# A change to a kernel

A Trainium2 kernel in raw Bass. Each change is traced through the code before it is run; then its result is given, and at the end why.

## The kernel

This version passes the check below. Parts that the changes do not touch are left out, as marked.

~~~python
import concourse.bass as bass
from concourse import mybir
from contextlib import ExitStack
FP = mybir.dt.float32
BF = mybir.dt.bfloat16
I32 = mybir.dt.int32
I16 = mybir.dt.int16
ALU = mybir.AluOpType
ACT = mybir.ActivationFunctionType
AX = mybir.AxisListType
P = 128
F = 16
GT = 104
CT = 4
HT = GT // 2
QN = GT // CT
HQ = QN // 2
PW = 16
DW = 20
KT = 25
KS = 5
C1 = 148
MAGIC = 12582912.0
ONE = 1
OUTSIDE = 1 << 20
W_SLO, W_DLO, W_DST, W_DROW, W_SRC, W_DHI, W_A2, W_A8 = 0, 1, 2, 3, 4, 5, 6, 8
class Shapes:
    def __init__(self, n_nodes, n_edges):
        self.n = n_nodes
        self.e = n_edges
        self.nb = -(-n_nodes // P)
        self.npad = self.nb * P
        self.last = n_nodes - (self.nb - 1) * P
        self.j = n_edges // P
# ... lines 35 to 40 stand in the diff
        n[0] += 1
        ins.then_inc(sem, 1)
        eng.wait_ge(sem, base + n[0])
        return n[0]
    step.count = n
    return step
def start_at_one(eng, *sems):
    for s in sems:
        eng.sem_inc(s, ONE)
def bc(ap, axis, shape):
    return ap.unsqueeze(axis).to_broadcast(shape)
# ... lines 52 to 57 stand in the diff
    a8_v = io["edge_attr_8"].rearrange("(p j) c -> p (j c)", p=P)
    with nc.cleanup_on_exit(), ExitStack() as ctx:
        def sb(name, shape, dt):
            return ctx.enter_context(nc.sbuf_tensor(name, shape, dt))
        def sem(name):
            return nc.alloc_semaphore("su_" + name)
# ... lines 64 to 75 stand in the diff
        before = sb("before", [P, 2, P + 1], FP)
        tri = sb("tri", [P, P], FP)
        ones = sb("ones", [P, P], FP)
        tno = sb("tile_no", [P, G], FP)
        nblk = sb("blocks_before_tile", [P, G], FP)
        tcol = sb("tile_col", [P, G], I32)
        fs = sb("fill_src", [P, GT * PW], FP)
        fd = sb("fill_dst", [P, HT * DW], FP)
        a2 = sb("a2_in", [P, KS, KT * 2], FP)
        a8 = sb("a8_in", [P, KS, KT * 8], FP)
        rows = sb("rows", [P, KS, KT, PW], FP)
        idx = sb("row_idx", [P, KS, KT], I32)
        ps_tot = ctx.enter_context(nc.psum_tensor("ps_tot", [P, 512], FP))
        ps_pre = ctx.enter_context(nc.psum_tensor("ps_pre", [P, 512], FP))
        s_key = [sem("key_src"), sem("key_dst")]
        s_fillc = sem("fill_const")
        s_tcol, s_tcolst = sem("tile_col"), sem("tile_col_stored")
        s_filled = sem("filled")
        s_const = sem("const")
        s_sum = sem("sums")
        s_dve = sem("dve_chain")
        s_cl = sem("count_loop")
        s_cla = sem("count_loop_act")
        s_prep = sem("keys_split")
# ... lines 100 to 105 stand in the diff
        s_puta = [sem(f"words_act{s}") for s in range(KS)]
        s_sent = [sem(f"rows_sent{s}") for s in range(KS)]
        s_free = [sem(f"rows_free{s}") for s in range(KS)]
        with nc.Block() as block:
            @block.sync
            def _(sp):
                sp.dma_start(key[0][:, :], src_v).then_inc(s_key[0], 16)
                sp.dma_start(key[1][:, :], dst_v).then_inc(s_key[1], 16)
                sp.wait_ge(s_fillc, 4)
                sp.dma_start(dr["S"].rearrange("(p g r) w -> p g (r w)", p=P, r=GT),
# ... lines 116 to 131 stand in the diff
                gp.memset(fd[:, :], 0.0).then_inc(s_fillc, 1)
                gp.wait_ge(s_fillc, 2)
                fs_w = fs[:, :].rearrange("p (r w) -> p r w", w=PW)
                gp.memset(fs_w[:, :, W_SLO:W_DLO + 1], -1.0)
                gp.memset(fs_w.bitcast(I32)[:, :, W_DROW:W_DROW + 1], OUTSIDE).then_inc(s_fillc, 1)
                gp.memset(fd[:, :].rearrange("p (r w) -> p r w", w=DW)[:, :, F:F + 1], -1.0).then_inc(s_fillc, 1)
                gp.iota(cst["iota"][:, :], pattern=[[1, P]], base=0, channel_multiplier=0,
                        allow_small_or_imprecise_dtypes=True)
                gp.iota(tno[:, :], pattern=[[GT, G]], base=0, channel_multiplier=1,
                        allow_small_or_imprecise_dtypes=True)
                gp.memset(ones[:, :], 1.0)
                gp.memset(cst["ident"][:, :], 0.0)
                gp.memset(before[:, :, :], 0.0).then_inc(s_const, 1)
                gp.wait_ge(s_const, 1)
                gp.affine_select(out=cst["ident"][:, :], in_=cst["ident"][:, :], compare_op=ALU.not_equal, fill=1.0,
                                 base=0, pattern=[[-1, P]], channel_multiplier=1)
                gp.affine_select(out=tri[:, :], in_=ones[:, :], compare_op=ALU.is_gt, fill=0.0,
                                 base=0, pattern=[[1, P]], channel_multiplier=-1).then_inc(s_const, 1)
                gp.wait_ge(s_filled, 32)
                start_at_one(gp, *s_free)
                with gp.Fori(0, n_it) as i:
                    for s in range(KS):
                        gp.wait_ge(s_put[s], i + 1)
                        gp.wait_ge(s_puta[s], i * 2 + 2 + ONE)
                        gp.sem_inc(s_begun, 1)
                        for k in range(KT):
                            gp.indirect_dma_start(
                                out=dr["S"], out_offset=bass.IndirectOffsetOnAxis(ap=idx[:, s, k:k + 1], axis=0),
                                in_=rows[:, s, k, :], in_offset=None).then_inc(s_sent[s], 16)
                        for done in ([s - 1] if s else []) + ([s] if s == KS - 1 else []):
                            gp.wait_ge(s_sent[done], (i + 1) * (16 * KT))
                            gp.sem_inc(s_free[done], 1)
            @block.tensor
            def _(pe):
                pe.wait_ge(s_const, 2)
                pe.wait_ge(s_cl, NE)
                pe.wait_ge(s_cla, 2 * NE)
                nc.tensor.matmul(ps_tot[:, 0:2 * NE], ones[:, :], cnt[:, :], start=True, stop=True)
                nc.tensor.matmul(ps_pre[:, 0:2 * NE], tri[:, :], cnt[:, :], start=True, stop=True).then_inc(s_sum, 1)
            @block.scalar
            def _(act):
                act.wait_ge(s_prep, 1)
                with act.Fori(0, NE) as b:
                    loop = counter(act, s_cla, b * 2)
                    loop(act.activation(slot[0], blk[1][:, :], ACT.Abs, bias=cst["iota"][:, bass.ds(b, 1)], scale=-1.0))
# ... lines 177 to 193 stand in the diff
                        act.activation(rows[:, s, :, W_A2:W_A2 + 2],
# ... lines 195 to 200 stand in the diff
                step(nc.vector.memset(base[:, :], 0.0))
                tmp = mask[:, :].bitcast(I32)
                for o in range(2):
                    dve.wait_ge(s_key[o], 16)
                    step(nc.vector.tensor_scalar(tmp, key[o][:, :], 7, None, ALU.arith_shift_right))
                    step(nc.vector.tensor_copy(blk[o][:, :], tmp))
                    step(nc.vector.tensor_scalar(tmp, key[o][:, :], P - 1, None, ALU.bitwise_and))
                    step(nc.vector.tensor_copy(low[o][:, :], tmp))
                dve.wait_ge(s_const, 2)
                dve.sem_inc(s_prep, 1)
                with dve.Fori(0, NE) as b:
                    loop = counter(dve, s_cl, b)
                    loop(nc.vector.tensor_scalar(scan[:, :], blk[0][:, :], cst["iota"][:, bass.ds(b, 1)], 0.0,
                                                 ALU.is_equal, ALU.add, accum_out=cnt[:, bass.ds(b, 1)]))
                dve.wait_ge(s_sum, 1)
                step(nc.vector.tensor_scalar(tiles[:, :], ps_tot[:, 0:2 * NE], (P - 1) / 2, 1.0 / P, ALU.add, ALU.mult))
                step(nc.vector.tensor_scalar(tiles[:, :], tiles[:, :], MAGIC, -MAGIC, ALU.add, ALU.add))
                for o in range(2):
                    part = tiles[:, o * NE:o * NE + NB]
                    step(nc.vector.tensor_tensor_scan(before[:, o, 1:NB + 1], part, part, 0.0, ALU.add, ALU.max))
                    step(nc.vector.scalar_tensor_tensor(out=base[:, o * NE:o * NE + NB], in0=before[:, o, 0:NB],
# ... lines 222 to 265 stand in the diff
                        r = rows[:, s, :, :]
                        ri = r.bitcast(I32)
                        def col(x):
                            return x[:, bass.ds(at, KT)].unsqueeze(2)
# ... lines 270 to 279 stand in the diff
        xc = ctx.enter_context(nc.sbuf_tensor("xc" + tag, [P, P * F], FP))
        sq = ctx.enter_context(nc.sbuf_tensor("sq" + tag, [P, P * F], FP))
        st = ctx.enter_context(nc.sbuf_tensor("st" + tag, [P, 4, P], FP))
        s_x = nc.alloc_semaphore("nx" + tag)
        s_c = nc.alloc_semaphore("nc" + tag)
        s_v = nc.alloc_semaphore("nv" + tag)
        s_r = nc.alloc_semaphore("nr" + tag)
        s_z = nc.alloc_semaphore("nz" + tag)
        x3, c3, q3, h3 = (v[0:NB, :].rearrange("p (l f) -> p l f", f=F) for v in (x, xc, sq, h))
        with nc.Block() as block:
            if io is not None:
                @block.gpsimd
                def _(gp):
                    gp.memset(x[:, :], 0.0).then_inc(s_z, 1)
                @block.sync
                def _(sp):
                    sp.wait_ge(s_z, 1)
                    full = sh.nb - 1
                    sp.dma_start(x[0:full, :], io["x"][0:full * P, :].rearrange("(b l) f -> b (l f)", l=P)).then_inc(s_x, 16)
                    sp.dma_start(x[full:NB, 0:sh.last * F],
                                 io["x"][full * P:sh.n, :].rearrange("(b l) f -> b (l f)", b=1)).then_inc(s_x, 16)
            @block.vector
            def _(dve):
                if io is not None:
                    dve.wait_ge(s_x, 32)
                step = counter(dve, s_c)
                full = [NB, P, F]
                step(nc.vector.tensor_reduce(st[0:NB, 0, :], x3, AX.X, ALU.add))
                step(nc.vector.tensor_scalar(st[0:NB, 0, :], st[0:NB, 0, :], 1.0 / F, None, ALU.mult))
                step(nc.vector.tensor_tensor(c3, x3, bc(st[0:NB, 0, :], 2, full), ALU.subtract))
                step(nc.vector.tensor_tensor(q3, c3, c3, ALU.mult))
                step(nc.vector.tensor_reduce(st[0:NB, 1, :], q3, AX.X, ALU.add))
                nc.vector.tensor_scalar(st[0:NB, 1, :], st[0:NB, 1, :], 1.0 / F, 1e-5, ALU.mult, ALU.add).then_inc(s_v, 1)
                dve.wait_ge(s_r, 1)
                step(nc.vector.reciprocal(st[0:NB, 3, :], st[0:NB, 2, :]))
                step(nc.vector.tensor_tensor(c3, c3, bc(st[0:NB, 3, :], 2, full), ALU.mult))
                step(nc.vector.tensor_scalar(h3, c3, 0.0, None, ALU.max))
            @block.scalar
            def _(act):
                act.wait_ge(s_v, 1)
                act.activation(st[0:NB, 2, :], st[0:NB, 1, :], ACT.Sqrt).then_inc(s_r, 1)
def node_matmul(nc, sh, tag, src, weights, C, cst, mode, out, extra=None):
    NB = sh.nb
# ... lines 323 to 327 left out
    with nc.cleanup_on_exit(), ExitStack() as ctx:
        def sb(name, shape, dt=FP):
            return ctx.enter_context(nc.sbuf_tensor(name + tag, shape, dt))
        def sem(name):
            return nc.alloc_semaphore(f"nm_{name}{tag}")
# ... lines 333 to 336 left out
        tp = [ctx.enter_context(nc.psum_tensor(f"tp{q}{tag}", [P, 512], FP)) for q in range(2)]
        pp = [ctx.enter_context(nc.psum_tensor(f"pp{k}{tag}", [P, 512], FP)) for k in range(n_pc)]
# ... lines 339 to 345 left out
        with nc.Block() as block:
            @block.gpsimd
            def _(gp):
# ... lines 349 to 351 left out
            def _(sp):
                sp.wait_ge(s_z, 1)
                for k in range(L):
                    at = 0
                    for w in weights:
                        c = w.shape[1]
                        sp.dma_start(wbd[F * k:F * k + F, k * C + at:k * C + at + c], w).then_inc(s_w, 16)
                        at += c
                if mode == "table":
                    start_at_one(sp, *s_st)
                    y = out.rearrange("(b l) c -> b (l c)", l=P)
                    with sp.Fori(0, P // L // 2) as i:
                        for q in range(2):
                            for k in range(n_pc):
                                sp.wait_ge(s_out[k], i * 2 + (q + 1) + ONE)
                            sp.sem_inc(s_begun, 1)
                            if extra is not None:
                                sp.wait_ge(s_ex, i * 4 + (2 * q + 2))
                            sp.dma_start(y[:, bass.ds((i * 2 + q) * (L * CW), L * CW)],
# ... lines 371 to 374 left out
            def _(pe):
                pe.wait_ge(s_w, 16 * L * len(weights))
                start_at_one(pe, *s_tp)
                with pe.Fori(0, P // L // 2) as i:
                    for q in range(2):
                        pe.wait_ge(s_hs[q], i + 1)
                        nc.tensor.transpose(tp[q][:, 0:NB], hs[0:NB, q, :], cst["ident"][0:NB, 0:NB]).then_inc(s_tp[q], 1)
# ... lines 382 to 387 left out
            def _(act):
# ... lines 389 to 391 left out
                with act.Fori(0, P // L // 2) as i:
                    for q in range(2):
                        act.wait_ge(s_tp[q], i + ONE)
                        act.activation(hs[0:NB, q, :], src[0:NB, bass.ds((i * 2 + q) * (L * F), L * F)],
# ... lines 396 to 406 left out
            def _(dve):
                dve.wait_ge(s_pad, 1)
                start_at_one(dve, *s_out[1::2], *([] if on_act else s_out[0::2]))
                with dve.Fori(0, P // L // 2) as i:
                    for q in range(2):
# ... lines 412 to 414 left out
                        for k in range(1 if on_act else 0, n_pc, 2 if on_act else 1):
# ... lines 416 to 418 left out
                            part = (slice(0, NB), q, slice(k * lp, (k + 1) * lp))
                            if mode == "table" and extra is None:
                                nc.vector.tensor_copy(stage[0:NB, q, k * lp:(k + 1) * lp, 0:C], prod).then_inc(s_out[k], 1)
                            elif mode == "table":
                                nc.vector.tensor_tensor(stage[0:NB, q, k * lp:(k + 1) * lp, 0:C], prod,
                                                        bc(extra["bias"][0:NB, :], 1, [NB, lp, C]), ALU.add).then_inc(s_out[k], 1)
                            elif mode == "copy":
                                nc.vector.tensor_scalar(out[0:NB, bass.ds(lo * F, lp * F)], pp[k][0:NB, 0:wid], extra, None,
                                                        ALU.mult).then_inc(s_out[k], 1)
                            elif mode == "final":
                                nc.vector.scalar_tensor_tensor(out=out[0:NB, bass.ds(lo * F, lp * F)], in0=pp[k][0:NB, 0:wid],
                                                               scalar=extra, in1=out[0:NB, bass.ds(lo * F, lp * F)],
                                                               op0=ALU.mult, op1=ALU.add).then_inc(s_out[k], 1)
                            else:
                                ag = extra[0:NB, bass.ds(lo * F, lp * F)].rearrange("p (l c) -> p l c", c=F)
                                st4 = stage[0:NB, q, k * lp:(k + 1) * lp, :].rearrange("p l (c o) -> p l c o", o=F)
                                nc.vector.tensor_tensor(st4, pp[k][0:NB, 0:wid].rearrange("p (l c o) -> p l c o", c=F, o=F),
                                                        bc(ag, 3, [NB, lp, F, F]), ALU.mult).then_inc(s_ch, 1)
                                dve.wait_ge(s_ch, n * n_pc + (k + 1))
                                nc.vector.tensor_reduce(
                                    out[0:NB, bass.ds(lo * F, lp * F)].rearrange("p (l c) -> p l c", c=F),
                                    stage[0:NB, q, k * lp:(k + 1) * lp, :].rearrange("p l (c o) -> p l o c", o=F),
                                    AX.X, ALU.add).then_inc(s_out[k], 1)
                        if mode == "table" and extra is not None:
                            nc.vector.tensor_copy(stage[0:NB, q, :, C:C + F],
                                                  src[0:NB, bass.ds(n * (L * F), L * F)].rearrange("p (l f) -> p l f", f=F)
                                                  ).then_inc(s_ex, 1)
                            nc.vector.tensor_copy(stage[0:NB, q, :, C + F:C + F + 1],
                                                  extra["dinv"][0:NB, bass.ds(n * L, L)].unsqueeze(2)).then_inc(s_ex, 1)
def edge_phase(nc, sh, layer, io, dr, cst, table, hist=None):
    G, NB = sh.g, sh.nb
    C = table.shape[1]
    M = F + 1 if layer == 0 else F
    tag = f"_L{layer}"
    with nc.cleanup_on_exit(), ExitStack() as ctx:
        def sb(name, shape, dt=FP):
            return ctx.enter_context(nc.sbuf_tensor(name + tag, shape, dt))
        def pb(name):
            return ctx.enter_context(nc.psum_tensor(name + tag, [P, 512], FP))
        def sem(name):
            return nc.alloc_semaphore(f"{name}{tag}")
# ... lines 460 to 462 left out
        payi = pay[:, :, :, :].bitcast(I32)
# ... lines 464 to 491 left out
        def half(i, hf):
            return dr["S"][bass.ds(i * (GT * P), GT * P), :].rearrange("(p t) w -> p t w", t=GT)[:, hf * HT:(hf + 1) * HT, :]
        with nc.Block() as block:
            @block.scalar
            def _(act):
# ... lines 497 to 501 left out
                with act.Fori(0, G) as i:
                    for q in range(QN):
                        s, m = q % 2, q // 2
                        if layer == 3:
                            act.wait_ge(s_pre[s], i * HQ + (m + 1) + ONE)
                            act.wait_ge(s_sc[s], i * HQ + m + ONE)
                            act.activation(msg[:, s, :, :], pre[:, s, :, :], ACT.Silu,
                                           scale=float(1.0 / (F * 8) ** 0.5)).then_inc(s_msg[s], 1)
# ... lines 510 to 521 left out
            def _(gp):
                def gather(i, q):
# ... lines 524 to 527 left out
                    gp.sem_inc(s_begun, 1)
                    hf, t0 = q // HQ, (q % HQ) * CT
                    for k in range(CT):
                        gp.indirect_dma_start(
                            out=rows[:, s, k, :], out_offset=None, in_=table,
                            in_offset=bass.IndirectOffsetOnAxis(ap=payi[:, hf, t0 + k, W_DST:W_DST + 1], axis=0)
# ... lines 534 to 539 left out
                with gp.Fori(0, G) as i:
# ... lines 541 to 545 left out
            def _(sp):
                start_at_one(sp, *s_st)
                with sp.Fori(0, G) as i:
                    for q in range(QN):
                        s, m = q % 2, q // 2
                        sp.wait_ge(s_ev[s], i * HQ + (m + 1) + ONE)
                        sums = dr["P"][bass.ds(i * GT + q * CT, CT), 0:M * P].rearrange("t (f l) -> f t l", l=P)
# ... lines 553 to 556 left out
            def _(pe):
# ... lines 558 to 561 left out
                with pe.Fori(0, G) as i:
# ... lines 563 to 580 left out
            def _(dve):
# ... lines 582 to 585 left out
                iota = cst["iota"]
                with dve.Fori(0, G) as i:
                    step = counter(dve, s_ch, i * (QN * per_chunk))
                    bstep = counter(dve, s_basis_ch, i * 10)
                    for q in range(QN):
                        s, m = q % 2, q // 2
                        hf, t0 = q // HQ, (q % HQ) * CT
                        turn = i * HQ + m
                        if q % HQ == 0:
                            dve.wait_ge(s_pay[hf], i * 16 + 16)
                            if layer == 0:
                                ph = pay[:, hf, :, W_A2:W_A2 + 2]
                                sh4 = [P, HT, 2, 4]
                                bstep(nc.vector.tensor_tensor(hat[:, :, :, :], bc(ph, 3, sh4),
                                                              cen[:, :].unsqueeze(1).unsqueeze(1).to_broadcast(sh4), ALU.subtract))
                                flat = hat[:, :, :, :].rearrange("p t a u -> p (t a u)")
                                bstep(nc.vector.scalar_tensor_tensor(out=flat, in0=flat, scalar=-1.0, in1=flat,
                                                                     op0=ALU.mult, op1=ALU.max))
                                bstep(nc.vector.tensor_scalar(flat, flat, -1.5, 1.0, ALU.mult, ALU.add))
                                bstep(nc.vector.tensor_scalar(hat[:, :, :, :], hat[:, :, :, :], 0.0, None, ALU.max))
                                bstep(nc.vector.tensor_tensor(
                                    basis[:, hf, :, :].rearrange("p t (u v) -> p t u v", v=4),
                                    bc(hat[:, :, 0, :], 3, [P, HT, 4, 4]), bc(hat[:, :, 1, :], 2, [P, HT, 4, 4]), ALU.mult))
                        dve.wait_ge(s_sc[s], turn + ONE)
                        here = pay[:, hf, t0:t0 + CT, :]
                        nc.vector.tensor_tensor(hot[:, s, :, :], bc(iota[:, :], 1, [P, CT, P]),
                                                here[:, :, W_SLO:W_SLO + 1].to_broadcast([P, CT, P]),
                                                ALU.is_equal).then_inc(s_hot[s], 1)
                        if layer == 0:
                            dve.wait_ge(s_hd[s], turn + ONE)
                            nc.vector.tensor_tensor(hlo[:, s, :, :], bc(iota[:, :], 1, [P, CT, P]),
                                                    here[:, :, W_DLO:W_DLO + 1].to_broadcast([P, CT, P]),
                                                    ALU.is_equal).then_inc(s_hh[s], 1)
                            nc.vector.tensor_tensor(hhi[:, s, :, :], bc(iota[:, 0:NB], 1, [P, CT, NB]),
                                                    here[:, :, W_DHI:W_DHI + 1].to_broadcast([P, CT, NB]),
                                                    ALU.is_equal).then_inc(s_hh[s], 1)
                        dve.wait_ge(s_gat[s], (turn + 1) * (16 * CT))
                        got = rows[:, s, :, :]
                        if layer == 0:
                            ba = basis[:, hf, t0:t0 + CT, :]
                            ins = nc.vector.tensor_tensor(
                                prod[:, :, :].rearrange("p t (k o) -> p t k o", o=F),
                                got.rearrange("p t (k o) -> p t k o", o=F), bc(ba, 3, [P, CT, F, F]), ALU.mult)
                            ins.then_inc(s_taken[s], 1)
                            dve.wait_ge(s_taken[s], turn + 1 + ONE)
                            nc.vector.tensor_reduce(msg[:, s, :, 0:F], prod[:, :, :].rearrange("p t (k o) -> p t o k", o=F),
                                                    AX.X, ALU.add).then_inc(s_msg[s], 1)
                            dve.wait_ge(s_msg[s], turn + 1 + ONE)
                        else:
                            a8 = here[:, :, W_A8:W_A8 + 8]
                            step(nc.vector.tensor_tensor(
                                prod[:, :, :].rearrange("p t (k o) -> p t k o", o=F),
                                got[:, :, 0:128].rearrange("p t (k o) -> p t k o", o=F), bc(a8, 3, [P, CT, 8, F]), ALU.mult))
                            red = prod[:, :, :].rearrange("p t (k o) -> p t o k", o=F)
                            if layer == 2:
                                step(nc.vector.tensor_reduce(pre[:, s, :, :], red, AX.X, ALU.add))
                                nc.vector.tensor_tensor(msg[:, s, :, :], pre[:, s, :, :], got[:, :, 128:144],
                                                        ALU.add).then_inc(s_msg[s], 1)
                                dve.wait_ge(s_msg[s], turn + 1 + ONE)
                            else:
                                dve.wait_ge(s_msg[s], turn + ONE)
                                nc.vector.tensor_reduce(pre[:, s, :, :], red, AX.X, ALU.add).then_inc(s_pre[s], 1)
                                dve.wait_ge(s_pre[s], turn + 1 + ONE)
                    if layer != 0:
                        assert step.count[0] == QN * per_chunk, step.count
# ... lines 651 to 653 left out
def sheaf_phase(nc, sh, io, dr, cst, table):
    G, NB = sh.g, sh.nb
    C = table.shape[1]
    CU = 9 * F + 1
    with nc.cleanup_on_exit(), ExitStack() as ctx:
        def sb(name, shape, dt=FP):
            return ctx.enter_context(nc.sbuf_tensor(name + "_L1", shape, dt))
        def pb(name, banks=1):
            return ctx.enter_context(nc.psum_tensor(name + "_L1", [P, 512 * banks], FP))
        def sem(name):
            return nc.alloc_semaphore(f"{name}_L1")
# ... lines 665 to 667 left out
        cols = sb("tile_cols", [1, sh.t + 2 * CT], I32)
        pay = sb("pay", [P, 2, HT, PW])
        payi = pay[:, :, :, :].bitcast(I32)
# ... lines 671 to 697 left out
        def half(i, hf):
            return dr["S"][bass.ds(i * (GT * P), GT * P), :].rearrange("(p t) w -> p t w", t=GT)[:, hf * HT:(hf + 1) * HT, :]
        def ahead(i, q, by):
            return (i, q + by) if q + by < QN else (i + 1, q + by - QN)
        with nc.Block() as block:
            @block.scalar
            def _(act):
# ... lines 705 to 710 left out
                def relu_hidden(n):
                    act.wait_ge(s_hidT, n + 1)
                    act.activation(hidT[:, :], ps_t[:, :], ACT.Relu).then_inc(s_hidTc, 1)
# ... lines 714 to 716 left out
                with act.Fori(0, G) as i:
# ... lines 718 to 734 left out
            def _(gp):
                def gather(i, q):
# ... lines 737 to 740 left out
                    gp.sem_inc(s_begun, 1)
                    hf, t0 = q // HQ, (q % HQ) * CT
                    for k in range(CT):
                        gp.indirect_dma_start(
                            out=rows[:, s, k, :], out_offset=None, in_=table,
                            in_offset=bass.IndirectOffsetOnAxis(ap=payi[:, hf, t0 + k, W_DST:W_DST + 1], axis=0)
                        ).then_inc(s_gat[s], 16)
                gp.memset(cols[:, :], 0).then_inc(s_colz, 1)
# ... lines 749 to 752 left out
                with gp.Fori(0, G) as i:
                    for q in range(QN):
# ... lines 755 to 758 left out
                        gp.sem_inc(s_begun, 1)
                        for k in range(CT):
                            gp.indirect_dma_start(
                                out=dr["D"], out_offset=bass.IndirectOffsetOnAxis(
                                    ap=payi[:, hf, t0 + k, W_DROW:W_DROW + 1], axis=0),
                                in_=dst[:, s, k, :], in_offset=None, bounds_check=sh.t * P - 1,
                                oob_is_err=False).then_inc(s_dsent[s], 16)
                        for d in ([q - 1] if q else []) + ([q] if q == QN - 1 else []):
                            gp.wait_ge(s_dsent[d % 2], (i * HQ + (d // 2 + 1)) * (16 * CT))
                            gp.sem_inc(s_dfree[d % 2], 1)
# ... lines 769 to 771 left out
            def _(sp):
# ... lines 773 to 775 left out
                sp.dma_start(cols[:, 0:sh.t], dr["cols"]).then_inc(s_tbl, 16)
# ... lines 777 to 781 left out
                with sp.Fori(0, G) as i:
                    for q in range(QN):
                        s, m = q % 2, q // 2
                        sp.wait_ge(s_ev[s], i * HQ + (m + 1) + ONE)
                        sums = dr["P"][bass.ds(i * GT + q * CT, CT), 0:F * P].rearrange("t (f l) -> f t l", l=P)
# ... lines 787 to 790 left out
            def _(pe):
# ... lines 792 to 795 left out
                def turn_one_hots(i, q):
                    s, m = q % 2, q // 2
                    n = i * QN + q
                    pe.load(regs, cols[0:1, bass.ds(n * CT, CT)])
                    at = [pe.snap(r, min_val=0, max_val=(NB - 1) * C) for r in regs]
                    pe.wait_ge(s_hot[s], i * HQ + (m + 1))
                    pe.wait_ge(s_hotTc, n + ONE)
                    for k in range(CT):
                        last = nc.tensor.transpose(ps_o[:, k * P:(k + 1) * P], hot[:, q % HQ, k, :], cst["ident"][:, :])
                    last.then_inc(s_hotT, 1)
                    return at
                def src_rows(i, q, at):
# ... lines 808 to 810 left out
                    for k in range(CT):
                        to = (k // 2) * 512 + (k % 2) * CU
                        last = nc.tensor.matmul(ps_g[:, to:to + CU], hotT[:, k * P:(k + 1) * P],
                                                tbl[:, bass.ds(at[k], CU)], start=True, stop=True)
                    last.then_inc(s_src, 1)
                def vectors(i, q):
# ... lines 817 to 819 left out
                    for k in range(CT):
                        last = nc.tensor.transpose(ps_t[:, k * P:(k + 1) * P], hid[:, k, :], cst["ident"][:, :])
                    last.then_inc(s_hidT, 1)
                    at = turn_one_hots(*ahead(i, q, 1))
# ... lines 824 to 829 left out
                    src_rows(*ahead(i, q, 1), at)
                src_rows(0, 0, turn_one_hots(0, 0))
                vectors(0, 0)
                with pe.Fori(0, G) as i:
# ... lines 834 to 843 left out
            def _(dve):
# ... lines 845 to 848 left out
                iota = cst["iota"]
                sh4 = [P, CT, 2, F]
                def one_hots(i, q):
# ... lines 852 to 855 left out
                    nc.vector.tensor_tensor(hot[:, q % HQ, :, :], bc(iota[:, :], 1, [P, CT, P]),
                                            pay[:, hf, t0:t0 + CT, W_SLO:W_SLO + 1].to_broadcast([P, CT, P]),
                                            ALU.is_equal).then_inc(s_hot[s], 1)
                def hidden(i, q):
# ... lines 860 to 866 left out
                    nc.vector.tensor_tensor(h4[:, :, :, 0:64], S[:, :, :, 0:64], D[:, :, :, 64:128], ALU.add)
                    nc.vector.tensor_tensor(h4[:, :, :, 64:128], D[:, :, :, 0:64], S[:, :, :, 64:128],
                                            ALU.add).then_inc(s_hid, 1)
                    c5 = cur[:, s, :, :, :].rearrange("p (a b) e f -> p a b e f", b=2)
                    nc.vector.tensor_tensor(c5[:, :, :, 0, :], D[:, :, :, 128:144],
                                            D[:, :, :, 144:145].to_broadcast([P, 2, 2, F]),
                                            ALU.mult).then_inc(s_taken[s], 1)
# ... lines 874 to 879 left out
                    nc.vector.tensor_tensor(cur[:, s, :, 1, :], cur[:, s, :, 1, :],
                                            bc(sc[:, 3, 0:CT], 2, [P, CT, F]), ALU.mult).then_inc(s_cur, 1)
# ... lines 882 to 884 left out
                with dve.Fori(0, G) as i:
                    step = counter(dve, s_ch, i * (QN * per_chunk))
                    for q in range(QN):
                        s, m = q % 2, q // 2
                        n = i * QN + q
                        turn = i * HQ + m
# ... lines 891 to 895 left out
                        nc.vector.tensor_tensor(v[:, :, :, :], ps_v[:, 0:CT * 2 * F].rearrange("p (t a f) -> p t a f", a=2, f=F),
                                                bc(b2[:, :, :], 1, sh4), ALU.add).then_inc(s_vread, 1)
# ... lines 898 to 903 left out
                        dve.wait_ge(s_sc[s], turn + ONE)
                        dve.wait_ge(s_dfree[s], turn + ONE)
# ... lines 906 to 921 left out
                        nc.vector.tensor_tensor(msg[:, s, :, :], now[:, :, 0, :], tv[:, :, 0, :], ALU.subtract).then_inc(s_msg[s], 1)
                        nc.vector.tensor_copy(dst[:, s, :, F:F + 1], pay[:, hf, t0:t0 + CT, W_DLO:W_DLO + 1])
                        nc.vector.tensor_tensor(dst[:, s, :, 0:F], now[:, :, 1, :], tv[:, :, 1, :], ALU.subtract).then_inc(s_dm[s], 1)
                        dve.wait_ge(s_dm[s], turn + 1)
                    assert step.count[0] == QN * per_chunk, step.count
def dst_phase(nc, sh, dr, cst):
    G = sh.g
    tag = "_D"
    with nc.cleanup_on_exit(), ExitStack() as ctx:
        def sb(name, shape, dt=FP):
            return ctx.enter_context(nc.sbuf_tensor(name + tag, shape, dt))
        def two(name):
            return [nc.alloc_semaphore(f"{name}{s}{tag}") for s in range(2)]
# ... lines 935 to 942 left out
        with nc.Block() as block:
            @block.scalar
            def _(act):
# ... lines 946 to 959 left out
            def _(sp):
# ... lines 961 to 970 left out
            def _(pe):
# ... lines 972 to 983 left out
            def _(dve):
# ... lines 985 to 991 left out
                        nc.vector.tensor_tensor(hot[:, s, :, :], bc(cst["iota"][:, :], 1, [P, CT, P]),
                                                pay[:, hf, t0:t0 + CT, F:F + 1].to_broadcast([P, CT, P]),
                                                ALU.is_equal).then_inc(s_hot[s], 1)
def combine_phase(nc, sh, tag, own, dr, cst, M, finish):
    G, NB = sh.g, sh.nb
    n_bank = -(-M * P // 512)
    with nc.cleanup_on_exit(), ExitStack() as ctx:
        part = ctx.enter_context(nc.sbuf_tensor("part" + tag, [P, 2, M * P], FP))
# ... lines 1000 to 1003 left out
        s_z, s_who, s_mm, s_fin, s_ch, s_cp = (nc.alloc_semaphore(f"cb_{n}{tag}")
# ... lines 1005 to 1008 left out
        with nc.Block() as block:
            @block.sync
            def _(sp):
                with sp.Fori(0, G) as i:
                    for s in range(2):
                        lo, hi = halves(s)
                        sp.wait_ge(s_mm, i * 2 + ONE)
                        sp.dma_start(part[0:GT, s, lo:hi], dr["P"][bass.ds(i * GT, GT), lo:hi]).then_inc(s_ld[s], 16)
            @block.gpsimd
            def _(gp):
                gp.memset(zero[:, :], 0.0).then_inc(s_z, 1)
            @block.tensor
            def _(pe):
# ... lines 1022 to 1039 left out
            def _(dve):
                with dve.Fori(0, G) as i:
                    dve.wait_ge(s_mm, i * 2 + ONE)
                    nc.vector.tensor_copy(who[0:GT, :], own[0:GT, bass.ds(i * NB, NB)]).then_inc(s_who, 1)
# ... lines 1044 to 1047 left out
            def _(act):
# ... lines 1049 to 1054 left out
def gnn(nc, sh, io, out):
    NB, G = sh.nb, sh.g
    def dram(name, shape):
        return nc.dram_tensor(name, shape, FP, kind="Internal").ap()
    dr = {
        "S": dram("edges_src_order", [(sh.t + GT) * P, PW]),
        "D": dram("messages_dst_order", [(sh.t + GT) * P, DW]),
        "P": dram("tile_sums", [sh.t, (F + 1) * P]),
        "cols": nc.dram_tensor("tile_cols", [1, sh.t], I32, kind="Internal").ap(),
    }
    table = [dram(f"table{l}", [sh.npad, c]) for l, c in enumerate((256, C1, 144, 128))]
    with ExitStack() as ctx:
        def sb(name, shape, dt=FP):
            return ctx.enter_context(nc.sbuf_tensor(name, shape, dt))
        cst = {
            "iota": sb("iota", [P, P]), "ident": sb("ident", [P, P]),
            "own_src": sb("own_src", [P, G * NB]), "own_dst": sb("own_dst", [P, G * NB]),
# ... lines 1072 to 1075 left out
        bias = sb("bias1", [P, P])
        norm_phase(nc, sh, "0", x, h, io=io)
        node_matmul(nc, sh, "_t0", h, [io["w0"]], 256, cst, "table", table[0])
        edge_phase(nc, sh, 0, io, dr, cst, table[0], hist=hist)
        def finish0(dve, bank, step, s_cp):
# ... lines 1081 to 1083 left out
            nc.vector.tensor_scalar(deg[0:NB, :], deg[0:NB, :], 1e-5, None, ALU.max).then_inc(s_cp, 1)
            dve.wait_ge(s_cp, 2)
            step(nc.vector.reciprocal(dinv[0:NB, :], deg[0:NB, :]))
        def root0(act, s_cp):
            act.wait_ge(s_cp, 1)
            act.activation(deg[0:NB, :], deg[0:NB, :], ACT.Sqrt).then_inc(s_cp, 1)
# ... lines 1090 to 1093 left out
        with nc.Block() as block:
            @block.vector
            def _(dve):
                nc.vector.memset(bias[:, :], 0.0).then_inc(s_bz, 1)
            @block.sync
            def _(sp):
                sp.wait_ge(s_bz, 1)
                sp.dma_start(bias[:, 0:64], io["b1"].partition_broadcast(P)).then_inc(s_bl, 16)
# ... lines 1102 to 1138 left out
        with nc.Block() as block:
            @block.scalar
            def _(act):
                act.activation(su[0:NB, :], u[0:NB, :], ACT.Silu, scale=1.0 / 16)
            @block.vector
            def _(dve):
# ... lines 1145 to 1147 left out
        with nc.Block() as block:
            @block.sync
            def _(sp):
# ... lines 1151 to 1182 left out
~~~

## The check

Each version is built for the chip and then run in the instruction-level simulator with its race detector on. The run must end, and the outputs must be finite and agree with the reference within bounds. A version can fail by a data race, a semaphore race, a deadlock, NaN or inf, wrong values, a read of memory that it has not written, or a refusal by the build. The simulator fills memory that was never written with NaN and refuses most reads of bytes that still belong to an earlier tile.

## Change 1, to the kernel above

~~~diff
--- before.py
+++ after.py
@@ -35,6 +35,8 @@
         self.g = -(-(self.j + self.nb) // GT)
         self.t = self.g * GT
         assert n_edges % P == 0 and self.j % (KT * KS) == 0 and self.nb <= P
+        turns = self.j // (KT * KS)
+        self.parts = next(k for k in (5, 2, 1) if turns % k == 0)
 def counter(eng, sem, base=0):
     n = [0]
     def step(ins):
@@ -52,6 +54,9 @@
 def setup_phase(nc, sh, io, dr, cst):
     J, NB, G = sh.j, sh.nb, sh.g
     n_it = J // (KT * KS)
+    parts = sh.parts
+    PJ = J // parts
+    IT = n_it // parts
     src_v = io["src"].rearrange("(p j) -> p j", p=P)
     dst_v = io["dst"].rearrange("(p j) -> p j", p=P)
     a2_v = io["edge_attr_2"].rearrange("(p j) c -> p (j c)", p=P)
@@ -64,12 +69,15 @@
         key = [sb("key_src", [P, J], I32), sb("key_dst", [P, J], I32)]
         blk = [sb("blk_src", [P, J], FP), sb("blk_dst", [P, J], FP)]
         low = [sb("low_src", [P, J], FP), sb("low_dst", [P, J], FP)]
-        pos = [sb("pos_src", [P, J], FP), sb("pos_dst", [P, J], FP)]
+        pos = sb("pos", [P, 2, PJ], FP)
+        slot_t = sb("slot_tile", [P, PJ], FP)
         mask = sb("mask", [P, J], FP)
         scan = sb("scan", [P, J], FP)
-        row = [mask[:, :].bitcast(I32), scan[:, :].bitcast(I32)]
+        row = [sb("row_src", [P, J], I32), sb("row_dst", [P, J], I32)]
         slot = [mask[:, :].bitcast(BF)[:, k * J:(k + 1) * J] for k in range(2)]
-        NE = NB + NB % 2
+        NE = -(-NB // (2 * IT)) * (2 * IT)
+        pairs = NE // (2 * IT)
+        assert NE <= P
         cnt = sb("cnt", [P, 2 * NE], FP)
         tiles = sb("tiles", [P, 2 * NE], FP)
         base = sb("base", [P, 2 * NE], FP)
@@ -100,6 +108,7 @@
         s_cp, s_mask = ([[sem(f"{n}_{o}{k}") for k in range(2)] for o in range(2)] for n in ("placed", "masked"))
         s_abs = [sem("distance_src"), sem("distance_dst")]
         s_scan = [sem("scanned_src"), sem("scanned_dst")]
+        s_part = sem("part_chain")
         s_begun, s_begun_d, s_begun_a = sem("begun_pool"), sem("begun_dve"), sem("begun_act")
         s_attr = [sem(f"attr{s}") for s in range(KS)]
         s_put = [sem(f"words_dve{s}") for s in range(KS)]
@@ -116,16 +125,16 @@
                              fs[:, :].unsqueeze(1).to_broadcast([P, G + 1, GT * PW])).then_inc(s_filled, 16)
                 sp.dma_start(dr["D"].rearrange("(p g r) w -> p g (r w)", p=P, r=HT),
                              fd[:, :].unsqueeze(1).to_broadcast([P, 2 * (G + 1), HT * DW])).then_inc(s_filled, 16)
-                sp.wait_ge(s_tcol, 1)
-                sp.dma_start(dr["cols"].rearrange("a (g t) -> (a t) g", t=GT), tcol[0:GT, :],
-                             allow_slow_non_contiguous=True).then_inc(s_tcolst, 16)
-                sp.wait_ge(s_tcolst, 16)
                 with sp.Fori(0, n_it) as i:
                     for s in range(KS):
                         sp.wait_ge(s_puta[s], i * 2 + ONE)
                         at = i * (KS * KT) + s * KT
                         sp.dma_start(a2[:, s, :], a2_v[:, bass.ds(at * 2, KT * 2)]).then_inc(s_attr[s], 16)
                         sp.dma_start(a8[:, s, :], a8_v[:, bass.ds(at * 8, KT * 8)]).then_inc(s_attr[s], 16)
+                sp.wait_ge(s_tcol, 1)
+                sp.dma_start(dr["cols"].rearrange("a (g t) -> (a t) g", t=GT), tcol[0:GT, :],
+                             allow_slow_non_contiguous=True).then_inc(s_tcolst, 16)
+                sp.wait_ge(s_tcolst, 16)
             @block.gpsimd
             def _(gp):
                 gp.memset(fs[:, :], 0.0).then_inc(s_fillc, 1)
@@ -177,17 +186,22 @@
                     act.sem_inc(s_begun_a, 1)
                     loop(act.activation(slot[0], slot[0], ACT.Relu, bias=1.0, scale=-1.0,
                                         accum_out=cnt[:, bass.ds(b + NE, 1)]))
-                for o in range(2):
-                    with act.Fori(0, NE // 2) as i:
-                        for k in range(2):
-                            act.wait_ge(s_cp[o][k], i + ONE)
-                            act.sem_inc(s_begun_a, 1)
-                            act.activation(slot[k], blk[o][:, :], ACT.Abs, bias=cst["iota"][:, bass.ds(i * 2 + k, 1)],
-                                           scale=-1.0).then_inc(s_abs[o], 1)
-                            act.wait_ge(s_abs[o], i * 2 + (k + 1))
-                            act.activation(slot[k], slot[k], ACT.Relu, bias=1.0, scale=-1.0).then_inc(s_mask[o][k], 1)
                 start_at_one(act, *s_puta)
-                with act.Fori(0, n_it) as i:
+                def masks(part, turn):
+                    for o in range(2):
+                        with act.Fori(0, pairs) as j:
+                            for k in range(2):
+                                done = part * (IT * pairs) + turn * pairs + j
+                                act.wait_ge(s_cp[o][k], done + ONE)
+                                act.sem_inc(s_begun_a, 1)
+                                act.activation(slot[k][:, 0:PJ], blk[o][:, bass.ds(part * PJ, PJ)], ACT.Abs,
+                                               bias=cst["iota"][:, bass.ds((turn * pairs + j) * 2 + k, 1)],
+                                               scale=-1.0).then_inc(s_abs[o], 1)
+                                act.wait_ge(s_abs[o], done * 2 + (k + 1))
+                                act.activation(slot[k][:, 0:PJ], slot[k][:, 0:PJ], ACT.Relu, bias=1.0,
+                                               scale=-1.0).then_inc(s_mask[o][k], 1)
+                def attributes(part, turn):
+                    i = part * IT + turn
                     for s in range(KS):
                         act.wait_ge(s_attr[s], i * 32 + 32)
                         act.wait_ge(s_free[s], i + ONE)
@@ -195,6 +209,14 @@
                                        a2[:, s, :].rearrange("p (k c) -> p k c", c=2), ACT.Copy).then_inc(s_puta[s], 1)
                         act.activation(rows[:, s, :, W_A8:W_A8 + 8],
                                        a8[:, s, :].rearrange("p (k c) -> p k c", c=8), ACT.Copy).then_inc(s_puta[s], 1)
+                with act.Fori(0, IT) as t:
+                    masks(0, t)
+                with act.Fori(0, parts - 1) as part:
+                    with act.Fori(0, IT) as t:
+                        masks(part + 1, t)
+                        attributes(part, t)
+                with act.Fori(0, IT) as t:
+                    attributes(parts - 1, t)
             @block.vector
             def _(dve):
                 step = counter(dve, s_dve)
@@ -222,44 +244,44 @@
                                                         scalar=float(P), in1=ps_pre[:, o * NE:o * NE + NB],
                                                         op0=ALU.mult, op1=ALU.add))
                 for o in range(2):
-                    step(nc.vector.memset(pos[o][:, :], 0.0))
                     start_at_one(dve, *s_cp[o])
-                    with dve.Fori(0, NE // 2) as i:
-                        for k in range(2):
-                            dve.wait_ge(s_mask[o][k], i + 1)
-                            nc.vector.tensor_tensor_scan(scan[:, :], slot[k], slot[k],
-                                                         base[:, bass.ds(i * 2 + (k + o * NE), 1)], ALU.add, ALU.max
-                                                         ).then_inc(s_scan[o], 1)
-                            dve.wait_ge(s_scan[o], i * 2 + (k + 1))
-                            dve.sem_inc(s_begun_d, 1)
-                            nc.vector.copy_predicated(pos[o][:, :], slot[k].bitcast(I16), scan[:, :]).then_inc(s_cp[o][k], 1)
-                            dve.wait_ge(s_cp[o][k], i + 1 + ONE)
-                t = blk[0][:, :]
-                for o in range(2):
-                    step(nc.vector.tensor_scalar(t, pos[o][:, :], -(P + 1) / 2, 1.0 / P, ALU.add, ALU.mult))
-                    step(nc.vector.tensor_scalar(t, t, MAGIC, -MAGIC, ALU.add, ALU.add))
-                    step(nc.vector.scalar_tensor_tensor(out=pos[o][:, :], in0=t, scalar=-float(P), in1=pos[o][:, :],
-                                                        op0=ALU.mult, op1=ALU.add))
-                    step(nc.vector.scalar_tensor_tensor(out=pos[o][:, :], in0=pos[o][:, :], scalar=float(GT), in1=t,
-                                                        op0=ALU.mult, op1=ALU.add))
-                    step(nc.vector.tensor_scalar(t, t, -(GT - 1) / 2, 1.0 / GT, ALU.add, ALU.mult))
-                    step(nc.vector.tensor_scalar(t, t, MAGIC, -MAGIC, ALU.add, ALU.add))
-                    step(nc.vector.scalar_tensor_tensor(out=pos[o][:, :], in0=t, scalar=float((P - 1) * GT),
-                                                        in1=pos[o][:, :], op0=ALU.mult, op1=ALU.add))
-                    step(nc.vector.tensor_scalar(row[o], pos[o][:, :], -float(GT), None, ALU.add))
-                for o, name in enumerate(("own_src", "own_dst")):
-                    own = cst[name][0:GT, :].rearrange("p (g b) -> p g b", b=NB)
-                    tn = tno[0:GT, :].unsqueeze(2).to_broadcast([GT, G, NB])
-                    sh3 = [GT, G, NB]
-                    past = pos[0][0:GT, 0:G * NB].rearrange("p (g b) -> p g b", b=NB)
-                    step(nc.vector.tensor_tensor(own, tn, bc(before[0:GT, o, 0:NB], 1, sh3), ALU.is_ge))
-                    step(nc.vector.tensor_tensor(past, tn, bc(before[0:GT, o, 1:NB + 1], 1, sh3), ALU.is_ge))
-                    step(nc.vector.tensor_tensor(own, own, past, ALU.subtract))
-                    if o == 0:
-                        step(nc.vector.tensor_reduce(nblk[0:GT, :], past, AX.X, ALU.add))
-                        nc.vector.tensor_scalar(tcol[0:GT, :], nblk[0:GT, :], float(NB - 1), float(C1),
-                                                ALU.min, ALU.mult).then_inc(s_tcol, 1)
-                with dve.Fori(0, n_it) as i:
+                def ranks(part, turn):
+                    for o in range(2):
+                        with dve.Fori(0, pairs) as j:
+                            for k in range(2):
+                                done = part * (IT * pairs) + turn * pairs + j
+                                first = base[:, bass.ds((turn * pairs + j) * 2 + (k + o * NE), 1)]
+                                dve.wait_ge(s_mask[o][k], done + 1)
+                                nc.vector.tensor_tensor_scan(scan[:, 0:PJ], slot[k][:, 0:PJ], slot[k][:, 0:PJ],
+                                                             first, ALU.add, ALU.max).then_inc(s_scan[o], 1)
+                                dve.wait_ge(s_scan[o], done * 4 + (2 * k + 1))
+                                nc.vector.tensor_copy(first, scan[:, PJ - 1:PJ]).then_inc(s_scan[o], 1)
+                                dve.sem_inc(s_begun_d, 1)
+                                nc.vector.copy_predicated(pos[:, o, :], slot[k][:, 0:PJ].bitcast(I16),
+                                                          scan[:, 0:PJ]).then_inc(s_cp[o][k], 1)
+                                dve.wait_ge(s_scan[o], done * 4 + (2 * k + 2))
+                                dve.wait_ge(s_cp[o][k], done + 1 + ONE)
+                def clear(part):
+                    pstep = counter(dve, s_part, part * 17)
+                    pstep(nc.vector.memset(pos[:, :, :], 0.0))
+                def rows_of(part):
+                    pstep = counter(dve, s_part, part * 17 + 1)
+                    t = slot_t[:, :]
+                    for o in range(2):
+                        at = pos[:, o, :]
+                        pstep(nc.vector.tensor_scalar(t, at, -(P + 1) / 2, 1.0 / P, ALU.add, ALU.mult))
+                        pstep(nc.vector.tensor_scalar(t, t, MAGIC, -MAGIC, ALU.add, ALU.add))
+                        pstep(nc.vector.scalar_tensor_tensor(out=at, in0=t, scalar=-float(P), in1=at,
+                                                             op0=ALU.mult, op1=ALU.add))
+                        pstep(nc.vector.scalar_tensor_tensor(out=at, in0=at, scalar=float(GT), in1=t,
+                                                             op0=ALU.mult, op1=ALU.add))
+                        pstep(nc.vector.tensor_scalar(t, t, -(GT - 1) / 2, 1.0 / GT, ALU.add, ALU.mult))
+                        pstep(nc.vector.tensor_scalar(t, t, MAGIC, -MAGIC, ALU.add, ALU.add))
+                        pstep(nc.vector.scalar_tensor_tensor(out=at, in0=t, scalar=float((P - 1) * GT), in1=at,
+                                                             op0=ALU.mult, op1=ALU.add))
+                        pstep(nc.vector.tensor_scalar(row[o][:, bass.ds(part * PJ, PJ)], at, -float(GT), None, ALU.add))
+                def words(part, turn):
+                    i = part * IT + turn
                     for s in range(KS):
                         dve.wait_ge(s_free[s], i + ONE)
                         at = i * (KS * KT) + s * KT
@@ -270,10 +292,35 @@
                         nc.vector.tensor_copy(r[:, :, W_SLO:W_SLO + 1], col(low[0][:, :]))
                         nc.vector.tensor_copy(r[:, :, W_DLO:W_DLO + 1], col(low[1][:, :]))
                         nc.vector.tensor_copy(ri[:, :, W_DST:W_DST + 1], col(key[1][:, :]))
-                        nc.vector.tensor_copy(ri[:, :, W_DROW:W_DROW + 1], col(row[1]))
+                        nc.vector.tensor_copy(ri[:, :, W_DROW:W_DROW + 1], col(row[1][:, :]))
                         nc.vector.tensor_copy(ri[:, :, W_SRC:W_SRC + 1], col(key[0][:, :]))
                         nc.vector.tensor_copy(r[:, :, W_DHI:W_DHI + 1], col(blk[1][:, :]))
                         nc.vector.tensor_copy(idx[:, s, :], row[0][:, bass.ds(at, KT)]).then_inc(s_put[s], 1)
+                clear(0)
+                with dve.Fori(0, IT) as t:
+                    ranks(0, t)
+                rows_of(0)
+                with dve.Fori(0, parts - 1) as part:
+                    clear(part + 1)
+                    with dve.Fori(0, IT) as t:
+                        ranks(part + 1, t)
+                        words(part, t)
+                    rows_of(part + 1)
+                with dve.Fori(0, IT) as t:
+                    words(parts - 1, t)
+                dve.wait_ge(s_put[KS - 1], n_it)
+                for o, name in enumerate(("own_src", "own_dst")):
+                    own = cst[name][0:GT, :].rearrange("p (g b) -> p g b", b=NB)
+                    tn = tno[0:GT, :].unsqueeze(2).to_broadcast([GT, G, NB])
+                    sh3 = [GT, G, NB]
+                    past = low[0][0:GT, 0:G * NB].rearrange("p (g b) -> p g b", b=NB)
+                    step(nc.vector.tensor_tensor(own, tn, bc(before[0:GT, o, 0:NB], 1, sh3), ALU.is_ge))
+                    step(nc.vector.tensor_tensor(past, tn, bc(before[0:GT, o, 1:NB + 1], 1, sh3), ALU.is_ge))
+                    step(nc.vector.tensor_tensor(own, own, past, ALU.subtract))
+                    if o == 0:
+                        step(nc.vector.tensor_reduce(nblk[0:GT, :], past, AX.X, ALU.add))
+                        nc.vector.tensor_scalar(tcol[0:GT, :], nblk[0:GT, :], float(NB - 1), float(C1),
+                                                ALU.min, ALU.mult).then_inc(s_tcol, 1)
 def norm_phase(nc, sh, tag, x, h, io=None, tail=None):
     NB = sh.nb
     with nc.cleanup_on_exit(), ExitStack() as ctx:
~~~

### Trace

1. Hunks in diff order.
- `Shapes`: adds `turns` and `self.parts`, the first of 5, 2, 1 that divides `turns`.
- `setup_phase` head: adds `parts`, `PJ = J // parts`, `IT = n_it // parts`.
- Buffers: `pos` becomes `[P, 2, PJ]`; `slot_t` `[P, PJ]` is new; `row` becomes two own `[P, J]` I32 tensors instead of views of `mask` and `scan`; `NE` is rounded to `2 * IT`; `pairs` is new. `slot[0]`, `slot[1]` stay the two BF halves of `mask`.
- Semaphore `s_part`.
- SP: the `s_tcol` wait and the `cols` store move after the attribute loop.
- ACT: the mask loop becomes `masks(part, turn)`, the attribute loop becomes `attributes(part, turn)`, interleaved.
- DVE: `start_at_one` on `s_cp`, then `ranks`, `clear`, `rows_of`, `words`; the `own_*` block moves to the end, with `past` in `low[0]`.

2. Sizes. The real J is not printed, so take J = 1250 and NB = 79 as an illustration: `n_it` = 10, `parts` = 5, `PJ` = 250, `IT` = 2, `NE` = 80, `pairs` = 20. Per partition `key`, `blk`, `low`, `mask`, `scan` are unchanged. Old `pos` took 2J words; now `row` takes 2J and `pos` plus `slot_t` take 3·PJ = 0.6J words, a growth of 3000 bytes here. That is small, and the total cannot be formed from the printed lines. `cnt`, `tiles` and `base` hold 2·NE words, and `assert NE <= P` keeps the matmul width 2·NE at most 256 columns, inside one 512-column bank.

3. Does a larger NE upset the counts? Both count loops run to NE, and PE waits `s_cl` NE and `s_cla` 2·NE, both following NE. The block index stays below 128, inside `iota`. Blocks at or beyond NB match no edge, so their `base` entry stays at the memset 0 and the carry rewrites that 0. Agreed.

4. Is the carried rank right? `ranks` scans `slot` from `first`, a column of `base`, then `tensor_copy(first, scan[:, PJ - 1:PJ])`. At part 0 the scan ends at base plus the matches in columns 0 to 249, which is what part 1 must start from. `turn * pairs + j` visits 0 to 39 over two turns, and `* 2 + k` visits 0 to 79, so each block is met once a part.

5. Counts of `s_scan[o]`. Each k gives two increments, each j four. At done = 0, k = 0: scan gives 1, wait `0*4 + 1`; copy gives 2. After `copy_predicated` there are waits for 2 and for `s_cp[o][0]` at 0 + 1 + ONE = 2. k = 1 waits for 3, then 4. At done = 39 (part 0's last): 39·4 + 4 = 160, equal to 40·4. Across parts `done` continues at 40. So `scan` is not overwritten while the copies still read it.

6. Counts of `s_abs[o]`: two per j, wait `done * 2 + (k + 1)`; at done 0 it is 1 and 2, at done 39 it is 79 and 80. `s_mask[o][k]`: one per j, wait `done + 1`. These agree.

7. Who protects `slot[k]` between o = 0 and o = 1? Both use the same halves of `mask`. Before writing, ACT runs `act.wait_ge(s_cp[o][k], done + ONE)`, which concerns only the same o. In the kernel before, DVE ran `start_at_one(dve, *s_cp[o])` inside the o loop, after the whole o = 0 loop with its waits `s_cp[o][k]` ≥ i + 1 + ONE. So the ONE on `s_cp[1]` arrived only when DVE had finished with the o = 0 masks. That gave the hand-over.

8. In the new code the lines are `for o in range(2):` `start_at_one(dve, *s_cp[o])`, followed directly by `def ranks`. All four `s_cp` stand at 1 before any mask is read. Trace part 0, turn 0, `pairs` = 20.
- ACT, o = 0, j = 19, k = 0: waits `s_cp[0][0]` ≥ 20, writes `slot[0]`, increments `s_mask[0][0]` to 20.
- ACT, k = 1: waits `s_cp[0][1]` ≥ 20, so DVE has finished j = 18, k = 1; writes `slot[1]`.
- ACT, o = 1, j = 0, k = 0: waits `s_cp[1][0]` ≥ 0 + 1, already true. It issues Abs into `slot[0][:, 0:PJ]`.
- DVE, o = 0, j = 19, k = 0: after `s_mask[0][0]` ≥ 20 it scans `slot[0]` and then reads it in `copy_predicated`, incrementing `s_cp[0][0]` to 21. Nothing on ACT between the j = 19 mask and the o = 1 Abs waits for 21.

9. Could another wait order it? `act.wait_ge(s_abs[o], ...)` is ACT's own increment. `s_begun_a` is only incremented in the lines shown. Apart from `s_cp[1][0]` ≥ 1, ACT's last wait on DVE is `s_cp[0][1]` ≥ 20, which precedes DVE's read of `slot[0]` at j = 19. The two engines have separate instruction streams that meet only through semaphores, as the Trainium skill's architecture overview says. So the ACT write and the two DVE reads of `slot[0]` are unordered. `slot[1]` has the same gap with o = 1, k = 1.

10. Is it only at one place? At the next turn, o = 0, done = 20 waits `s_cp[0][0]` ≥ 21, met by o = 0's own last use, while DVE may still be reading the o = 1, j = 19 mask in `slot[0]`. The gap recurs at every o change. In timing, ACT needs one Abs and one Relu on `slot[1]` before reaching it, while DVE needs a scan, a copy and a predicated copy on `slot[0]`, so a real overlap is plausible.

11. Remaining places. `clear` and `rows_of` use 1 + 16 = 17 `s_part` steps, matching `part * 17`; every step waits for itself, so `pos` is clean before `ranks`, and `row` columns of `part` are complete before `words(part, t)`. `words` index i = part·IT + turn covers 0 to 9, agreeing with the Pool loop's `i + 1` and `i * 2 + 2 + ONE`.

12. Deadlock through interleaving? ACT order is masks(1, 0), attributes(0, 0); DVE order is ranks(1, 0), words(0, 0). Pool frees `s_free` from both `s_put` and `s_puta`, and each engine reaches the same turn without needing a later one. SP's `cols` store now waits for `s_tcol`, raised after the last words, with its attribute loop already ended. No cycle.

13. `past` in `low[0]` spans G·NB = 13·79 = 1027 columns, inside 1250, and follows `dve.wait_ge(s_put[KS - 1], n_it)`, after the last reads of `low[0]` on the same in-order queue. Closed.

14. Weighing. The arithmetic, counts and hand-overs of rows hold. The fault is the lost hand-over of `slot[k]` between the source and destination masks: `start_at_one` on `s_cp[1]` no longer follows the o = 0 loop. It is missing on every schedule and is met in the first turn of part 0, ahead of any wrong values it may cause. The race detector is expected to report ACT's Abs write against DVE's read of `slot`.

Verdict before the run: it fails with a data race (chance of passing: 4 in 100).

### Result

The version failed with a data race.

~~~text
RaceCondition: Single-core race (core 0)
WRITE(mask) without proper synchronization with prior op READ(mask) which is DVE instruction #171, but this WRITE is only synchronized with DVE instructions through #170.
Prior Instruction I-965 : DVE TensorScalarPtr out=[dt.float32@scan_set:[[3125, 128], [1, 625]]] in=[dt.bfloat16@mask_set:[[6250, 128], [1, 625]], dt.float32@base_set:R[DVE_tmp_970][[200, 128], [1, 1]], dt.bfloat16@mask_set:[[6250, 128], [1, 625]]] op0=AluOpType.add reverse0=False op1=AluOpType.max reverse1=False apply_transpose=False is_tensor_scalar_addr=False is_scalar_tensor_tensor=True is_tensor_tensor_scan=True negate_second_output=False  update:S[su_scanned_src]++1
Current Instruction I-679 : ACT Activation out=[dt.bfloat16@mask_set:[[6250, 128], [1, 625]]] in=[dt.float32@blk_dst_set:[[3125, 128], [1, 625]], dt.float32@iota_set:R[Activation_tmp_677][[128, 128], [1, 1]], -1, 0] func=ActivationFunctionType.Abs  update:S[su_distance_dst]++1
~~~

## Trying a fix

Steps 8 and 10 found it. DVE #171 is the scan reading `mask`, counted by `su_scanned_src`; ACT's Abs, counted by `su_distance_dst`, is ordered only through #170. The 625 is `PJ`. Waiting on the other side's `s_cp` before each `o` mends both directions and both halves.

~~~diff
--- before.py
+++ after.py
@@ -190,4 +190,6 @@
                 def masks(part, turn):
                     for o in range(2):
+                        for k in range(2):
+                            act.wait_ge(s_cp[1 - o][k], part * (IT * pairs) + turn * pairs + (o * pairs + ONE))
                         with act.Fori(0, pairs) as j:
                             for k in range(2):
~~~

Before destination masks ACT waits for every source `s_cp` of that turn; before source masks, for every destination `s_cp` of the turns before. With `pairs` = 10 these thresholds are 11 at the first change and 11 at the next turn. DVE reaches each without later ACT work, so no cycle appears. No space is added. A second fault in the nested loops, hidden so far, is the main risk, and the counts make it unlikely. Chance of passing: 88 in 100.

The patched version passed the check.

The pass confirms the two hand-overs, from source to destination masks and from one turn to the next; the patched version was not run on a chip. The patch cures the fault but orders slightly more than needed. Both `k` waits stand before the first Abs, so ACT's work on `slot[0]` also waits for DVE's last read of `slot[1]`. That overlap is given up at each change of `o`; the change itself stays whole.

## Why change 1 failed

Deciding rule, from the message: a write must be synchronized with the earlier read of the same bytes. Before the change the ONE on `s_cp[1]` followed the whole o = 0 loop, whose own waits protected the slots. The Trainium skill's architecture overview calls unsynchronized access by independent engines a real hazard, so results on a chip can be wrong too; it was not run there.

The trace in hindsight. Steps 7 to 9 decided it and hold. Steps 2 to 13 used illustrative sizes (`pairs` = 20, `PJ` = 250); the run's sizes are 10 and 625, so the decisive thresholds 20 and 21 become 10 and 11, with the same gap. Step 10's turn-to-turn gap is the same fault, and the patched version closes it too: turn 1, o = 0 waits for 11 on both `s_cp[1]` semaphores. The space that step 2 left open is settled by the build, since both versions were built and run; on `low[0]` and the interleaving of steps 12 and 13 the pass speaks for the simulator only.

To carry over. When a semaphore's starting increment is moved out of a loop, check whether its old place was the hand-over of a buffer shared between that loop's trips, and recount the first wait of the next trip against the last reader of the one before.
